# A change to a kernel

A Trainium2 kernel in raw Bass. Each change is traced through the code before it is run; then its result is given, and at the end why.

## The inputs

The reference program's inputs, by name, type and shape:

~~~text
L0_attn_x: float32 [4, 2048, 256]
L0_attn_in_proj_w: float32 [128, 256]
L0_attn_log_decay: float32 [64]
L0_attn_frequency: float32 [64]
L0_attn_coupling: float32 [4, 16, 16]
L0_attn_out_proj_w: float32 [256, 128]
L0_attn_gate_w: float32 [256, 256]
L0_attn_gate_b: float32 [256]
L0_attn_n1_g: float32 [256]
L0_attn_n1_b: float32 [256]
L0_attn_n2_g: float32 [256]
L0_attn_n2_b: float32 [256]
L0_attn_mlp_w1: float32 [1024, 256]
L0_attn_mlp_b1: float32 [1024]
L0_attn_mlp_w2: float32 [256, 1024]
L0_attn_mlp_b2: float32 [256]
L0_ffn_ln_gamma: float32 [256]
L0_ffn_ln_beta: float32 [256]
L0_ffn_fc1_q: int32 [256, 1024]
L0_ffn_fc1_scales: float32 [2, 1024]
L0_ffn_fc1_bias: float32 [1024]
L0_ffn_fc2_q: int32 [1024, 256]
L0_ffn_fc2_scales: float32 [8, 256]
L0_ffn_fc2_bias: float32 [256]
~~~

## The kernel

This version passes the check below. Parts that the changes do not touch are left out, as marked.

~~~python
from contextlib import ExitStack
import concourse.bass as bass
from concourse import mybir
F32 = mybir.dt.float32
F32R = mybir.dt.float32r
I32 = mybir.dt.int32
ALU = mybir.AluOpType
ACT = mybir.ActivationFunctionType
P = 128
EPS = 1e-5
ROUND_TO_INT = 12582912.0
ROUND_TO_13_BITS = 1536.0
INV_TWO_PI = 0.15915494309189535
TURN = 6.283185
def build(nc, x, in_proj_w, log_decay, frequency, coupling, out_proj_w, gate_w, gate_b, n1_g, n1_b,
          n2_g, n2_b, mlp_w1, mlp_b1, mlp_w2, mlp_b2, ln_gamma, ln_beta, fc1_q, fc1_scales, fc1_bias,
          fc2_q, fc2_scales, fc2_bias, out):
    B, T, D = x.shape
# ... lines 19 to 21 left out
    M = mlp_w1.shape[0]
    KT = D // P
    MT = M // P
    PAIRS = MT // 2
    GT = 512
    ST = GT // P
# ... lines 28 to 30 left out
    assert K2 == P and GT == 512 and D == 256 and fc1_q.shape == (D, M) and fc1_scales.shape[0] == KT
# ... lines 32 to 34 left out
    with ExitStack() as ctx:
        def sb(name, shape, dt=F32):
            return ctx.enter_context(nc.sbuf_tensor(name, shape, dt))
        def sem(name):
            return ctx.enter_context(nc.semaphore(name))
# ... lines 40 to 42 left out
        wup_hi, wup_lo = (sb(f"wup_{h}", [P, KT, M], F32R) for h in ("hi", "lo"))
        wdown_hi, wdown_lo = (sb(f"wdown_{h}", [P, MT, D], F32R) for h in ("hi", "lo"))
        fup_hi, fup_lo = (sb(f"fup_{h}", [P, KT, M], F32R) for h in ("hi", "lo"))
        fdown_hi, fdown_lo = (sb(f"fdown_{h}", [P, MT, D], F32R) for h in ("hi", "lo"))
# ... lines 47 to 58 left out
        rest = (("n2_g", n2_g, KT), ("gamma", ln_gamma, KT), ("beta", ln_beta, KT), ("b1", mlp_b1, MT),
                ("fb1", fc1_bias, MT))
        NEARLY, NREST = (sum(n for _, _, n in batch) for batch in (early, rest))
        NROW = NEARLY + NREST
        early_rows, rest_rows = sb("early_rows", [NEARLY, P]), sb("rest_rows", [NREST, P])
        vec_cols = sb("vec_cols", [P, NROW])
# ... lines 65 to 69 left out
        def col(name, k=0):
            return vec_cols[:, cols[name][0] + k:cols[name][0] + k + 1]
        eps_tile = sb("eps_tile", [P, ST])
        dots = sb("dots", [P, 1 + KT + MT])
        beta_bias = dots[:, 0:1]
# ... lines 75 to 80 stand in the diff
        xn = sb("xn", [P, ST, D])
        xT_hi, xT_lo = (sb(f"xT_{h}", [P, KT, GT], F32R) for h in ("hi", "lo"))
        rot = sb("rot", [P, 2, GT])
        scanned = sb("scanned", [P, GT])
        turned_hi, turned_lo = (sb(f"turned_{h}", [P, GT], F32R) for h in ("hi", "lo"))
        gate = sb("gate", [P, ST, D])
        mid = sb("mid", [P, 4, ST * D])
        x1, x1b, x2n = (mid[:, k, :].rearrange("p (t d) -> p t d", d=D) for k in range(3))
        hid = mid[:, 3, :].rearrange("p (m n) -> p m n", n=GT)
# ... lines 90 to 112 left out
                self.done = sem(f"{name}_done")
                self.partsd = sem(f"{name}_partsd")
                self.ratiod = sem(f"{name}_ratiod")
        st_x, st_1, st_2, st_y, st_z = (Stat(n, d) for n, d in
                                        (("sx", True), ("s1", False), ("s2", False), ("sy", True), ("sz", False)))
        raw_w1 = [tab[:, 2 * GT:4 * GT].rearrange("p (c d) -> p c d", d=D) for tab in (cos_t, sin_t)]
        def w1_rows(c):
            return raw_w1[c // ST][:, c % ST, :]
        raw_w2 = mid[:, 2:4, :]
        flat = late[:, :, :].rearrange("p a b -> p (a b)")
        raw_in = flat[:, 0:D]
        raw_gate = flat[:, 2 * D:2 * D + KT * D].rearrange("p (e d) -> p e d", d=D)
        raw_out = flat[:, 4 * D:5 * D].rearrange("p (e k) -> p e k", k=P)
        outT = flat[:, 5 * D:6 * D]
        junk = rot[:, 1, 0:D]
        gate_fan = flat[:, 7 * D:8 * D].rearrange("p (e q) -> p e q", q=P)
        TAB = GT + GB
        tab = [flat[:, 8 * D + k * TAB:8 * D + (k + 1) * TAB] for k in range(3)]
        starts = sb("starts", [P, 2, GB])
        ffn_up = sb("ffn_up", [P, KT * M])
        ffn_scale = late[:, 0:2, :].rearrange("p a b -> p (a b)")
        ffn_down = late[:, 2:4, :].rearrange("p a b -> p (a b)")
        ps_hid = ctx.enter_context(nc.psum_tensor("ps_hid", [P, 2, 2, GT], F32))
        ps_acc = ctx.enter_context(nc.psum_tensor("ps_acc", [P, ST, D], F32))
# ... lines 137 to 139 left out
        bc_in = sem("bc_in")
        rest_in = sem("rest_in")
        rest_bc_in = sem("rest_bc_in")
        small_in = sem("small_in")
        coup_lower = sem("coup_lower")
# ... lines 145 to 150 stand in the diff
        ident_zero = sem("ident_zero")
        dve_setup = sem("dve_setup")
        cols_ps, cols_done = sem("cols_ps"), sem("cols_done")
        prep_T = sem("prep_T")
        prep_hi = sem("prep_hi")
        prep_lo = sem("prep_lo")
        outT_done = sem("outT_done")
        fan_done = sem("fan_done")
        gate_bias_made = sem("gate_bias_made")
# ... lines 160 to 164 left out
        centred = sem("centred")
        deq_done = sem("deq_done")
        fhi_done = sem("fhi_done")
        flo_done = sem("flo_done")
        fbias_ps = sem("fbias_ps")
        up_bias_made = sem("up_bias_made")
        fup_bias_made = sem("fup_bias_made")
# ... lines 172 to 193 left out
        act_done = sem("act_done")
# ... lines 195 to 207 left out
        def step(i, s):
            if isinstance(i, int) and (i == 0 or i == G):
# ... lines 210 to 213 left out
        class Stages:
            def __init__(self, front=True, mlp=True, ffn=True, final=True, next_stat=True,
                         turn_y=0, turn=1, beta=2, gate=3, out=4, norm=6, turn2=7, close=2):
                self.front, self.mlp, self.ffn, self.final, self.next_stat = front, mlp, ffn, final, next_stat
# ... lines 218 to 220 left out
            def slots(self):
                return [s for s in range(SLOTS) if (self.mlp if s < PAIRS else self.ffn)]
        def stages(i):
            on = dict(front=i + 1 < G, mlp=0 <= i < G, ffn=1 <= i <= G, final=2 <= i, next_stat=i + 2 < G)
# ... lines 225 to 242 left out
        def _(sp):
            def load_x(n, par):
                sp.dma_start(x_in[:, par, :, :], x_rows[n]).then_inc(x_loaded, 16)
            def rows(dst, batch, loaded):
                a = 0
                for _, vec, n in batch:
                    if vec.shape[0] == n * P:
                        sp.dma_start(dst[a:a + n, :], vec.rearrange("(k p) -> k p", p=P)).then_inc(loaded, 16)
                    else:
                        for half in range(2):
                            sp.dma_start(dst[a:a + 1, half * K:(half + 1) * K],
                                         vec.rearrange("(a k) -> a k", a=1)).then_inc(loaded, 16)
                    a += n
            load_x(0, 0)
            rows(early_rows, early, rows_in)
            sp.dma_start(vec_bc[:, 0, :], n1_b.partition_broadcast(P)).then_inc(bc_in, 16)
            w1_parts = mlp_w1.rearrange("(a c p) d -> a p c d", a=2, p=P)
            for half in range(2):
                sp.dma_start(raw_w1[half], w1_parts[half]).then_inc(w1_in, 16)
            rows(rest_rows, rest, rest_in)
            for k, vec in enumerate((n2_b, mlp_b2, fc2_bias)):
                sp.dma_start(vec_bc[:, 1 + k, :], vec.partition_broadcast(P)).then_inc(rest_bc_in, 16)
            sp.dma_start(raw_w2, mlp_w2.rearrange("(e p) m -> p e m", p=P)).then_inc(w2_in, 16)
            sp.wait_ge(st_x.agg, 1)
            load_x(1, 1)
            sp.dma_start(ffn_up[:, :].bitcast(I32).rearrange("p (k m) -> p k m", m=M),
                         fc1_q.rearrange("(k p) m -> p k m", p=P)).then_inc(q1_in, 16)
# ... lines 270 to 282 stand in the diff
                    sp.dma_start(out_rows[i - 2], zb).then_inc(stored, 16)
                if on.mlp and on.next_stat:
                    sp.wait_ge(y_done, i + 1)
                    sp.dma_start(x_in[:, par, :, :], x_rows[i + 2]).then_inc(x_loaded, 16)
            run(sp, iteration)
            sp.wait_ge(stored, 16 * G)
        @block.gpsimd
        def _(pool):
            nc.gpsimd.memset(ident[:], 0.0).then_inc(ident_zero, 1)
            pool.wait_ge(ident_zero, 1)
            nc.gpsimd.affine_select(out=ident[:], in_=ident[:], compare_op=ALU.not_equal, fill=1.0, base=0,
                                    pattern=[[-1, P]], channel_multiplier=1).then_inc(const_made, 1)
            nc.gpsimd.memset(eps_tile[:], EPS).then_inc(const_made, 1)
            nc.gpsimd.memset(half_power[:, 0, :], -0.5).then_inc(const_made, 1)
            nc.gpsimd.memset(half_power[:, 1, :], 0.5).then_inc(const_made, 1)
# ... lines 298 to 310 stand in the diff
                last = nc.gpsimd.tensor_tensor(st.var[:, 0, :], st.mv[:, :, 1], eps_tile[:, :], ALU.add)
                if st.double:
                    last = nc.gpsimd.tensor_scalar(st.var[:, 1, :], st.mv[:, :, 1], 1.0 + EPS, EPS * EPS,
                                                   ALU.mult, ALU.add)
                last.then_inc(st.eps, 1)
                nc.gpsimd.tensor_scalar(st.neg[:, :], st.mv[:, :, 0], -1.0, 0.0, ALU.mult, ALU.add)
# ... lines 317 to 327 left out
            def free_x(n):
                def f():
                    if not isinstance(n, int) or n > 0:
# ... lines 331 to 333 left out
            def couple():
                blocks = coup[:, :].rearrange("p (h k) -> p h k", k=KH)
                pool.wait_ge(small_in, 16 * 5)
                nc.gpsimd.affine_select(out=blocks, in_=coup_raw[:, :].unsqueeze(1).to_broadcast([P, 2 * H, KH]),
                                        compare_op=ALU.is_ge, fill=0.0, base=0, pattern=[[-KH, 2 * H], [0, KH]],
                                        channel_multiplier=1).then_inc(coup_lower, 1)
                pool.wait_ge(coup_lower, 1)
# ... lines 341 to 354 stand in the diff
                        if not isinstance(i, int) or i > 2:
                            pool.wait_ge(z_scaled, i - 2)
                    stat(st_z, i - 2, free_z)
                    pool.wait_ge(y_shift_done, i - 1)
                    pool.wait_ge(st_z.done, i - 1)
                    nc.gpsimd.tensor_tensor(st_z.neg[:, :], st_z.shift[:, :], y_shift[par][:, :],
                                            ALU.add).then_inc(z_shift, 1)
                    pool.wait_ge(z_scaled, i - 1)
                    nc.gpsimd.tensor_tensor(zb, zb, y[par], ALU.add).then_inc(out_done, 1)
                if on.front:
                    def free_1():
                        if not isinstance(i, int) or i >= 0:
                            pool.wait_ge(x2n_done, i + 1)
                    stat(st_1, i + 1, free_1)
                if on.mlp:
                    def free_2():
                        if not isinstance(i, int) or i > 0:
# ... lines 372 to 375 left out
                    def free_y():
                        if not isinstance(i, int) or i > 0:
# ... lines 378 to 380 left out
                if isinstance(i, int) and i == -1:
                    stat(st_x, 1, free_x(1))
                if on.front:
                    pool.wait_ge(x1_done, i + 2)
                    if on.mlp:
                        pool.wait_ge(y_done, i + 1)
                    if isinstance(i, int) and i == -1:
                        pool.wait_ge(rest_bc_in, 16 * 3)
                    nc.gpsimd.tensor_tensor(x1b, x1, over_rows(mlp_b2_bc), ALU.add).then_inc(x1b_done, 1)
# ... lines 390 to 396 stand in the diff
            def transpose(dst, src):
                k = src.partition_size()
# ... lines 399 to 405 stand in the diff
            for k in range(KT):
                transpose(staged(0)[:, k * P:(k + 1) * P], raw_in[:, k * P:(k + 1) * P])
            for k in range(KT):
                for e in range(KT):
# ... lines 410 to 415 left out
            def finish_small_weights():
# ... lines 417 to 420 left out
                for e in range(KT):
                    last = nc.tensor.matmul(ps_acc[:, 1, e * P:(e + 1) * P], gate_fan[:, e, :], ident[:],
                                            start=True, stop=True)
                last.then_inc(gate_bias_ps, 1)
            def turn_rest_rows():
                pe.wait_ge(rest_in, 16 * 5)
                transpose(ps_acc[:, 2, 0:NREST], rest_rows[:, :]).then_inc(cols_ps, 1)
            def turn_up_weights(k):
                pe.wait_ge(w1_in, 32)
                pe.wait_ge(prep_hi, 1 if k == 0 else 3)
                pe.wait_ge(prep_lo, 1 if k == 0 else 2)
                for c in range(MT):
                    last = transpose(staged(k)[:, c * P:(c + 1) * P], w1_rows(c)[:, k * P:(k + 1) * P])
                last.then_inc(prep_T, 1)
            def turn_down_weights(half):
                pe.wait_ge(w2_in, 16)
                pe.wait_ge(prep_hi, 2 if half == 0 else 4)
                pe.wait_ge(prep_lo, 3 + half)
                for c in range(MT // 2):
                    for e in range(KT):
                        a = e * M + (half * MT // 2 + c) * P
                        last = transpose(staged(half)[:, (KT * c + e) * P:(KT * c + e + 1) * P],
                                         raw_w2.rearrange("p a b -> p (a b)")[:, a:a + P])
# ... lines 444 to 453 stand in the diff
                for k in range(KT):
                    for t in range(ST):
                        last = transpose(ps_aux[:, k, t * P:(t + 1) * P], src[:, t, k * P:(k + 1) * P])
                last.then_inc(done, 1)
# ... lines 458 to 461 left out
            def rows_product(dst, t, a_hi, a_lo, w_hi, w_lo, first, final):
                return three(dst[:, t, :], a_hi, a_lo, w_hi, w_lo, start=first and t % 2 == 0, stop=final,
                             skip_group_check=True)
            def up(i, s):
                k = step(i, s)
                w_hi, w_lo, a_hi, a_lo = (wup_hi, wup_lo, x1T_hi, x1T_lo) if s < PAIRS else (fup_hi, fup_lo, yT_hi, yT_lo)
                if s == 0:
# ... lines 469 to 483 stand in the diff
                    m = 2 * (s % PAIRS) + h
                    for c in range(KT):
                        last = three(ps_hid[:, s % 2, h, :], w_hi[:, c, m * P:(m + 1) * P],
                                     w_lo[:, c, m * P:(m + 1) * P], a_hi[:, c, :], a_lo[:, c, :],
                                     start=(c == 0), stop=(c == KT - 1))
                last.then_inc(up_done, 1)
            def down(i, s):
                k = step(i, s)
# ... lines 492 to 499 stand in the diff
                    if isinstance(i, int) and i == G:
# ... lines 501 to 506 stand in the diff
                    m = 2 * (s % PAIRS) + h
                    for t in range(ST):
                        tile = slice(t * P, (t + 1) * P)
                        last = rows_product(ps_acc, t, hid_hi[:, s % 2, h, tile], hid_lo[:, s % 2, h, tile],
                                            w_hi[:, m, :], w_lo[:, m, :], first and h == 0, final and h == 1)
                last.then_inc(down_done, 1)
            def iteration(i, par, on):
                n = i + 1
                first = isinstance(i, int) and i == -1
                second = isinstance(i, int) and i == 0
# ... lines 517 to 520 left out
                def turns(place):
                    if place == on.turn_y and on.ffn:
                        if isinstance(i, int) and i == G:
# ... lines 524 to 526 left out
                    if place == on.turn and on.front:
                        if on.ffn:
                            pe.wait_ge(yT_hid, i)
                            pe.wait_ge(yT_lod, i)
                        if isinstance(i, int) and i == 0:
# ... lines 532 to 535 left out
                        if first:
                            turn_rest_rows()
                            turn_up_weights(0)
                    if place == on.beta and on.front:
# ... lines 540 to 545 left out
                        if first:
                            finish_small_weights()
                for s in range(SLOTS):
# ... lines 549 to 560 left out
                    if s == on.out and on.front:
# ... lines 562 to 564 left out
                        for t in range(ST):
                            tile = slice(t * P, (t + 1) * P)
                            last = rows_product(aux_rows, t, turned_hi[:, tile], turned_lo[:, tile],
                                                wout_hi[:, :], wout_lo[:, :], True, True)
                        last.then_inc(out_ps, 1)
# ... lines 570 to 575 stand in the diff
                    if s == 0 and on.final:
                        if not isinstance(i, int) or i != G:
                            down(i - 1, SLOTS - 1)
                    elif s > 0 and s - 1 in on.slots():
# ... lines 580 to 586 stand in the diff
            def scaled(dst, src, scale=1.0, bias=0.0):
                return nc.scalar.activation(dst, src, ACT.Identity, scale=scale, bias=bias)
            def staged(b):
                return ps_hid[:, b, :, :].rearrange("p a n -> p (a n)")
            act.dma_start(raw_in, in_proj_w).then_inc(small_in, 16)
            act.dma_start(raw_gate, gate_w.rearrange("(e p) d -> p e d", p=P)).then_inc(small_in, 16)
            act.dma_start(raw_out, out_proj_w.rearrange("(e p) k -> p e k", p=P)).then_inc(small_in, 16)
# ... lines 594 to 600 stand in the diff
                act.wait_ge(prep_T, 1)
                for k in range(KT):
                    scaled(win_hi[:, k, :], staged(0)[:, k * P:(k + 1) * P], col("n1_g", k))
                    last = scaled(wgate_hi[:, k, :], staged(0)[:, GT + k * D:GT + (k + 1) * D], col("n1_g", k))
                last.then_inc(prep_hi, 1)
# ... lines 606 to 611 left out
            def out_weights():
                act.wait_ge(prep_T, 4)
                scaled(wout_hi[:, :], staged(1)[:, GT:GT + D]).then_inc(prep_hi, 1)
            def up_weights(k):
                act.wait_ge(cols_done, 2)
                act.wait_ge(prep_T, 3 if k == 0 else 5)
                scaled(wup_hi[:, k, :], staged(k), col("n2_g", k)).then_inc(prep_hi, 1)
            def down_weights(half):
# ... lines 620 to 625 stand in the diff
                    last = scaled(fup_hi[:, k, :], ffn_up[:, k * M:(k + 1) * M], col("gamma", k))
                last.then_inc(fhi_done, 1)
            def ffn_down_weights():
                act.wait_ge(deq_done, 2)
                scaled(fdown_hi[:, :, :].rearrange("p c d -> p (c d)"), ffn_down, 0.5).then_inc(fhi_done, 1)
            def norm_rows(dst, src, st, done):
                for t in range(ST):
                    last = scaled(dst[:, t, :], src[:, t, :], st.r[:, t:t + 1], st.shift[:, t:t + 1])
                last.then_inc(done, 1)
            def high(dst, done):
                scaled(dst[:, :, :].rearrange("p a n -> p (a n)"),
                       ps_aux[:, :, :].rearrange("p a n -> p (a n)")).then_inc(done, 1)
            def activate(i, s):
                k = step(i, s)
                bias = up_bias if s < PAIRS else fup_bias
                act.wait_ge(up_done, k + 1)
                if not isinstance(k, int) or k >= 1:
                    act.wait_ge(lo_done, k)
                if not isinstance(k, int) or k >= 2:
                    act.wait_ge(down_done, k - 1)
                for h in range(2):
                    m = 2 * (s % PAIRS) + h
                    nc.scalar.activation(hid[:, h, :], ps_hid[:, s % 2, h, :], ACT.Silu, bias=bias[:, m:m + 1])
                    last = nc.scalar.activation(hid_hi[:, s % 2, h, :], ps_hid[:, s % 2, h, :], ACT.Silu,
                                                bias=bias[:, m:m + 1])
                last.then_inc(act_done, 1)
            def iteration(i, par, on):
                n = i + 1
                first = isinstance(i, int) and i == -1
                second = isinstance(i, int) and i == 0
                third = isinstance(i, int) and i == 1
                def norm_x():
                    act.wait_ge(st_x.done, n + 1)
                    if not isinstance(n, int) or n >= 1:
                        act.wait_ge(x1_done, n)
                    norm_rows(xn, x_in[:, 1 - par, :, :], st_x, xn_done)
                def turns(place):
                    if place == on.turn_y and on.ffn:
                        act.wait_ge(yT_ps, i)
                        high(yT_hi, yT_hid)
                        if third:
                            norm_x()
                    if place == on.turn and on.front:
                        act.wait_ge(xT_ps, n + 1)
                        high(xT_hi, xT_hid)
                        if first:
# ... lines 672 to 677 stand in the diff
                        act.wait_ge(zb_done, m)
                    norm_rows(yn, y[p], st_y, yn_done)
                if second:
                    norm_x()
                for s in range(SLOTS):
                    turns(s - 0.5)
                    if s == 0 and second:
# ... lines 685 to 688 left out
                    if s == PAIRS and isinstance(i, int) and i == 1:
                        act.wait_ge(fup_bias_made, 1)
                    if s in on.slots():
                        activate(i, s)
                    if s == 0 and on.ffn and not third:
                        turns(s)
                    if s == 0 and on.front and not second and not third:
                        norm_x()
                        if first:
# ... lines 698 to 705 stand in the diff
                        act.wait_ge(z_shift, i - 1)
                        for t in range(ST):
                            last = scaled(zb[:, t, :], zb[:, t, :], st_z.r[:, t:t + 1], st_z.neg[:, t:t + 1])
                        last.then_inc(z_scaled, 1)
                    if s == on.gate and on.front:
                        act.wait_ge(back_done, n + 1)
                        scaled(turned_hi[:, :], rot[:, 0, :]).then_inc(turned_hid, 1)
                        act.wait_ge(gate_pre, n + 1)
                        nc.scalar.activation(gate[:, :, :], gate[:, :, :], ACT.Tanh, scale=0.5).then_inc(gate_done, 1)
# ... lines 715 to 724 stand in the diff
                        norm_y(i, par)
            run(act, iteration)
        @block.vector
        def _(dve):
            made = [0]
# ... lines 730 to 733 left out
            def staged(b):
                return ps_hid[:, b, :, :].rearrange("p a n -> p (a n)")
            def stats(st, src, n):
                if not isinstance(n, int) or n >= 1:
# ... lines 738 to 750 left out
            nc.vector.tensor_copy(vec_cols[:, 0:NEARLY], ps_acc[:, 0, 0:NEARLY]).then_inc(cols_done, 1)
            dve.wait_ge(cols_done, 1)
            turns, whole, coarse, fine = (tiny[:, k:k + 1] for k in range(4))
            link(nc.vector.tensor_scalar(turns, col("frequency"), INV_TWO_PI, None, ALU.mult))
            link(nc.vector.tensor_scalar(whole, turns, ROUND_TO_INT, -ROUND_TO_INT, ALU.add, ALU.add))
            link(nc.vector.tensor_tensor(turns, turns, whole, ALU.subtract))
            link(nc.vector.tensor_scalar(coarse, turns, ROUND_TO_13_BITS, -ROUND_TO_13_BITS, ALU.add, ALU.add))
            link(nc.vector.tensor_tensor(fine, turns, coarse, ALU.subtract))
            def dot(k, src, vec):
                link(nc.vector.tensor_tensor_reduce(out=junk, in0=src, in1=vec, scale=1.0, scalar=0.0,
                                                    op0=ALU.mult, op1=ALU.add, accum_out=dots[:, k:k + 1]))
# ... lines 762 to 769 left out
            dve.wait_ge(prep_hi, 1)
            for k in range(KT):
                low(win_lo[:, k, :], staged(0)[:, k * P:(k + 1) * P], col("n1_g", k), win_hi[:, k, :])
                low(wgate_lo[:, k, :], staged(0)[:, GT + k * D:GT + (k + 1) * D], col("n1_g", k),
                    wgate_hi[:, k, :], prep_lo if k == KT - 1 else None)
            def small_sums():
                for e in range(KT):
# ... lines 777 to 783 stand in the diff
                last.then_inc(fan_done, 1)
                dve.wait_ge(prep_T, 2)
                nc.vector.tensor_scalar(outT, staged(1)[:, 0:D], 0.5, None, ALU.mult).then_inc(outT_done, 1)
            def gate_bias_rows():
                dve.wait_ge(gate_bias_ps, 1)
                nc.vector.tensor_copy(gate_bias[:], ps_acc[:, 1, 0:D]).then_inc(gate_bias_made, 1)
                dve.wait_ge(gate_bias_made, 1)
            def rest_columns():
                dve.wait_ge(cols_ps, 2)
                nc.vector.tensor_copy(vec_cols[:, NEARLY:NROW], ps_acc[:, 2, 0:NREST]).then_inc(cols_done, 1)
                dve.wait_ge(cols_done, 2)
            def tables():
                pos = cos_t[:, 0:TAB]
                link(nc.vector.tensor_scalar(tab[0], pos, coarse, None, ALU.mult))
                link(nc.vector.tensor_scalar(tab[1], tab[0], ROUND_TO_INT, -ROUND_TO_INT, ALU.add, ALU.add))
                link(nc.vector.tensor_tensor(tab[0], tab[0], tab[1], ALU.subtract))
                link(nc.vector.scalar_tensor_tensor(out=tab[0], in0=pos, scalar=fine, in1=tab[0],
                                                    op0=ALU.mult, op1=ALU.add))
                link(nc.vector.tensor_scalar(tab[1], tab[0], ROUND_TO_INT, -ROUND_TO_INT, ALU.add, ALU.add))
                nc.vector.tensor_tensor(tab[2], tab[0], tab[1], ALU.subtract).then_inc(tables_arg, 1)
                dve.wait_ge(tables_arg, 1)
                link(nc.vector.tensor_scalar(tab[0], tab[0], 0.25, None, ALU.add))
                link(nc.vector.tensor_scalar(tab[1], tab[0], ROUND_TO_INT, -ROUND_TO_INT, ALU.add, ALU.add))
                nc.vector.tensor_tensor(tab[0], tab[0], tab[1], ALU.subtract).then_inc(tables_arg, 1)
            def decay_table():
                dve.wait_ge(decay_tanh, 1)
                link(nc.vector.tensor_scalar(tiny[:, 6:7], tiny[:, 5:6], 0.5, 0.5, ALU.mult, ALU.add))
                link(nc.vector.tensor_scalar(decay[:], decay[:], tiny[:, 6:7], None, ALU.add))
            def out_weights():
                dve.wait_ge(prep_hi, 3)
                low(wout_lo[:, :], staged(1)[:, GT:GT + D], 1.0, wout_hi[:, :], prep_lo)
            def up_weights(k):
                dve.wait_ge(prep_hi, 2 if k == 0 else 4)
                low(wup_lo[:, k, :], staged(k), col("n2_g", k), wup_hi[:, k, :], prep_lo)
            def up_biases():
                dve.wait_ge(w1_in, 32)
                dve.wait_ge(rest_bc_in, 16 * 3)
                for m in range(MT):
                    dot(1 + KT + m, w1_rows(m), n2_b_bc)
                a = cols["b1"][0]
                nc.vector.tensor_tensor(up_bias[:], dots[:, 1 + KT:], vec_cols[:, a:a + MT],
                                        ALU.add).then_inc(up_bias_made, 1)
            def down_weights(half):
                dve.wait_ge(prep_hi, 5 + half)
                part = slice(half * MT // 2, (half + 1) * MT // 2)
                low(wdown_lo[:, part, :].rearrange("p c d -> p (c d)"), staged(half), 1.0,
                    wdown_hi[:, part, :].rearrange("p c d -> p (c d)"), prep_lo)
# ... lines 831 to 834 left out
            def later_table(q):
# ... lines 836 to 844 left out
                link(nc.vector.scalar_tensor_tensor(out=sin_t[:, part], in0=s0, scalar=c, in1=rot[:, 1, :],
                                                    op0=ALU.mult, op1=ALU.add))
            def ffn_up_weights():
                dve.wait_ge(fhi_done, 1)
                for k in range(KT):
                    low(fup_lo[:, k, :], ffn_up[:, k * M:(k + 1) * M], col("gamma", k), fup_hi[:, k, :],
                        flo_done if k == KT - 1 else None)
# ... lines 852 to 858 stand in the diff
                low(fdown_lo[:, :, :].rearrange("p c d -> p (c d)"), ffn_down, 0.5,
                    fdown_hi[:, :, :].rearrange("p c d -> p (c d)"), flo_done)
            def wide(buf):
                return buf.rearrange("p a n -> p (a n)")
            def low_of_aux(dst, hi, done):
                nc.vector.tensor_tensor(wide(dst[:, :, :]), wide(ps_aux[:, :, :]),
                                        wide(hi[:, :, :]).bitcast(F32), ALU.subtract).then_inc(done, 1)
            def low_of_hidden(i, s):
                k = step(i, s)
                dve.wait_ge(act_done, k + 1)
                if not isinstance(k, int) or k >= 2:
# ... lines 870 to 873 left out
            def iteration(i, par, on):
                n = i + 1
                first = isinstance(i, int) and i == -1
                second = isinstance(i, int) and i == 0
                third = isinstance(i, int) and i == 1
                def recur():
                    if isinstance(n, int):
# ... lines 881 to 887 left out
                    nc.vector.scalar_tensor_tensor(out=rot[:, 0, :], in0=ps_aux[:, 0, :], scalar=beta_bias,
                                                   in1=cos_t[:, table], op0=ALU.add, op1=ALU.mult)
                    for to, of in halves:
                        last = nc.vector.scalar_tensor_tensor(
                            out=rot[to, 1, :], in0=ps_aux[of, 0, :], scalar=beta_bias[of, :],
                            in1=sin_t[of, table], op0=ALU.add, op1=ALU.mult)
                    last.then_inc(rot_done, 1)
                    if second:
                        low_of_hidden(0, 0)
                    dve.wait_ge(rot_done, n + 1)
                    nc.vector.tensor_tensor(rot[:, 0, :], rot[:, 0, :], rot[:, 1, :],
                                            ALU.add).then_inc(turned_in, 1)
                    if isinstance(n, int) and n == 0:
# ... lines 901 to 907 left out
                    nc.vector.tensor_tensor_scan(scanned[:], decay[:], rot[:, 0, :], start, ALU.mult,
                                                 ALU.add).then_inc(scan_done, 1)
# ... lines 910 to 920 left out
                def turns(place):
                    if place == on.turn_y and on.ffn:
                        dve.wait_ge(yT_hid, i)
                        low_of_aux(yT_lo, yT_hi, yT_lod)
                    if place == on.turn and on.front:
                        dve.wait_ge(xT_hid, n + 1)
                        low_of_aux(xT_lo, xT_hi, xT_lod)
                        if first:
# ... lines 929 to 935 left out
                def add_y(m, p):
# ... lines 937 to 939 left out
                    for t in range(ST):
                        last = nc.vector.scalar_tensor_tensor(
                            out=y[p][:, t, :], in0=x1b[:, t, :], scalar=st_2.r[:, t:t + 1],
                            in1=x_in[:, p, t, :], op0=ALU.mult, op1=ALU.add)
# ... lines 944 to 949 left out
                    stats(st_x, x_in[:, p, :, :], m + 2)
                for s in range(SLOTS):
                    turns(s - 0.5)
                    if s == 0 and second:
# ... lines 954 to 959 stand in the diff
                        low_of_hidden(i, s)
                    if s == 0 and third:
# ... lines 962 to 968 stand in the diff
                    if s == 0 and on.final:
                        dve.wait_ge(down_done, step(i - 1, SLOTS - 1) + 1)
                        nc.vector.tensor_tensor(zb, ps_acc[:, :, :], zb, ALU.add).then_inc(z_done, 1)
                        dve.wait_ge(z_done, i - 1)
                        if not isinstance(i, int) or i > 2:
                            dve.wait_ge(z_scaled, i - 2)
# ... lines 975 to 982 stand in the diff
                        dve.wait_ge(turned_hid, n + 1)
                        nc.vector.tensor_tensor(turned_lo[:, :], rot[:, 0, :], turned_hi[:, :].bitcast(F32),
                                                ALU.subtract).then_inc(turned_lod, 1)
                        dve.wait_ge(gate_ps, n + 1)
                        if first:
                            gate_bias_rows()
                        nc.vector.tensor_tensor(gate[:, :, :], aux_rows, over_rows(gate_bias[:]),
# ... lines 990 to 997 stand in the diff
                        nc.vector.scalar_tensor_tensor(out=gate[:, :, :], in0=gate[:, :, :], scalar=1.0,
                                                       in1=aux_rows, op0=ALU.add, op1=ALU.mult).then_inc(gated, 1)
                        if second:
                            low_of_hidden(i, s)
                    if s == 4 and on.mlp:
                        dve.wait_ge(down_done, step(i, PAIRS - 1) + 1)
                        dve.wait_ge(x1b_done, i + 1)
                        nc.vector.tensor_tensor(x1b, ps_acc[:, :, :], x1b, ALU.add).then_inc(x2_done, 1)
                    if s == on.turn2 and second:
                        low_of_x1T()
                    if s == on.out and on.front:
                        dve.wait_ge(st_x.ratiod, n + 1)
                        dve.wait_ge(gated, n + 1)
                        if on.mlp:
                            dve.wait_ge(x1b_done, n)
                            dve.wait_ge(x2n_done, n)
                        for t in range(ST):
                            last = nc.vector.scalar_tensor_tensor(
                                out=x1[:, t, :], in0=xn[:, t, :], scalar=st_x.ratio[:, t:t + 1],
                                in1=gate[:, t, :], op0=ALU.mult, op1=ALU.add)
                        last.then_inc(x1_done, 1)
                        dve.wait_ge(x1_done, n + 1)
                        stats(st_1, x1, n)
                        if first:
                            dve.wait_ge(x_loaded, 16 * 2)
# ... lines 1023 to 1036 stand in the diff
                        for t in range(ST):
                            last = nc.vector.scalar_tensor_tensor(
# ... lines 1039 to 1050 stand in the diff
                        stats_of_next(i, par)
            run(dve, iteration)
_INS = ["L0_attn_x", "L0_attn_in_proj_w", "L0_attn_log_decay", "L0_attn_frequency", "L0_attn_coupling",
        "L0_attn_out_proj_w", "L0_attn_gate_w", "L0_attn_gate_b", "L0_attn_n1_g", "L0_attn_n1_b",
        "L0_attn_n2_g", "L0_attn_n2_b", "L0_attn_mlp_w1", "L0_attn_mlp_b1", "L0_attn_mlp_w2", "L0_attn_mlp_b2",
# ... lines 1056 to 1072 left out
~~~

## The check

Each version is built for the chip and then run in the instruction-level simulator with its race detector on. The run must end, and the outputs must be finite and agree with the reference within bounds. A version can fail by a data race, a semaphore race, a deadlock, NaN or inf, wrong values, a read of memory that it has not written, or a refusal by the build. The simulator fills memory that was never written with NaN and refuses most reads of bytes that still belong to an earlier tile.

## Change 1, to the kernel above

~~~diff
--- before.py
+++ after.py
@@ -75,6 +75,7 @@
         gate_col = sb("gate_col", [P, KT])
         up_bias = sb("up_bias", [P, MT])
         fup_bias = sb("fup_bias", [P, MT])
+        zero_point = sb("zero_point", [P, 1])
         tiny = sb("tiny", [P, 8])
         fc2_half = sb("fc2_half", [P, D])
         x_in = sb("x_in", [P, 2, ST, D])
@@ -145,6 +146,7 @@
         coup_made = sem("coup_made")
         w1_in, w2_in = sem("w1_in"), sem("w2_in")
         q1_in, q2_in = sem("q1_in"), sem("q2_in")
+        scales1_in, scales2_in = sem("scales1_in"), sem("scales2_in")
         x_loaded = sem("x_loaded")
         stored = sem("stored")
         const_made = sem("const_made")
@@ -270,13 +272,13 @@
             sp.wait_ge(prep_T, 4)
             sp.wait_ge(gate_bias_ps, 1)
             sp.dma_start(ffn_scale.rearrange("p (k m) -> p k m", m=M),
-                         fc1_scales.partition_broadcast(P)).then_inc(q1_in, 16)
+                         fc1_scales.partition_broadcast(P)).then_inc(scales1_in, 16)
             sp.wait_ge(tables_sin, 2)
             sp.dma_start(ffn_down.bitcast(I32).rearrange("p (c d) -> p c d", d=D),
                          fc2_q.rearrange("(c p) d -> p c d", p=P)).then_inc(q2_in, 16)
             sp.wait_ge(deq_done, 1)
             sp.dma_start(ffn_scale.rearrange("p (c d) -> p c d", d=D),
-                         fc2_scales.partition_broadcast(P)).then_inc(q2_in, 16)
+                         fc2_scales.partition_broadcast(P)).then_inc(scales2_in, 16)
             def iteration(i, par, on):
                 if on.final:
                     sp.wait_ge(out_done, i - 1)
@@ -298,13 +300,14 @@
             nc.gpsimd.memset(carry_mask[:, 0:1], 0.0).then_inc(const_made, 1)
             nc.gpsimd.memset(carry_mask[:, 1:GB], 1.0).then_inc(const_made, 1)
             nc.gpsimd.memset(tiny[:, 4:5], -TURN).then_inc(const_made, 1)
+            nc.gpsimd.memset(zero_point[:, :], -128.0).then_inc(const_made, 1)
             nc.gpsimd.iota(cos_t[:, 0:GT], pattern=[[1, GT]], base=0, channel_multiplier=0,
                            allow_small_or_imprecise_dtypes=True).then_inc(const_made, 1)
             nc.gpsimd.iota(cos_t[:, GT:TAB], pattern=[[GT, GB]], base=0, channel_multiplier=0,
                            allow_small_or_imprecise_dtypes=True).then_inc(const_made, 1)
-            pool.wait_ge(const_made, 9)
+            pool.wait_ge(const_made, 10)
             nc.gpsimd.memset(tiny[K:K2, 4:5], TURN).then_inc(const_made, 1)
-            pool.wait_ge(const_made, 10)
+            pool.wait_ge(const_made, 11)
             def stat(st, n, free):
                 pool.wait_ge(st.agg, n + 1)
                 free()
@@ -341,14 +344,13 @@
                 nc.gpsimd.affine_select(out=blocks, in_=blocks, compare_op=ALU.is_ge, fill=0.0, base=KH - 1,
                                         pattern=[[KH, 2 * H], [0, KH]],
                                         channel_multiplier=-1).then_inc(coup_made, 1)
-            def dequantise(k, w, loaded):
-                pool.wait_ge(loaded, 32)
-                nc.gpsimd.tensor_scalar(w, w.bitcast(I32), -128.0, 0.0, ALU.add, ALU.add).then_inc(centred, 1)
+            def dequantise(k, w, scales_in):
                 pool.wait_ge(centred, k + 1)
+                pool.wait_ge(scales_in, 16)
                 nc.gpsimd.tensor_tensor(w, w, ffn_scale, ALU.mult).then_inc(deq_done, 1)
             stat(st_x, 0, free_x(0))
             couple()
-            dequantise(0, ffn_up[:, :], q1_in)
+            dequantise(0, ffn_up[:, :], scales1_in)
             def iteration(i, par, on):
                 if on.final:
                     def free_z():
@@ -390,7 +392,7 @@
                 if on.next_stat and not (isinstance(i, int) and i == -1):
                     stat(st_x, i + 2, free_x(i + 2))
                 if isinstance(i, int) and i == -1:
-                    dequantise(1, ffn_down, q2_in)
+                    dequantise(1, ffn_down, scales2_in)
             run(pool, iteration)
         @block.tensor
         def _(pe):
@@ -399,7 +401,7 @@
                 return nc.tensor.transpose(dst, src, ident[0:k, 0:k])
             def staged(b):
                 return ps_hid[:, b, :, :].rearrange("p a n -> p (a n)")
-            pe.wait_ge(const_made, 10)
+            pe.wait_ge(const_made, 11)
             pe.wait_ge(rows_in, 16 * 6)
             transpose(ps_acc[:, 0, 0:NEARLY], early_rows[:, :]).then_inc(cols_ps, 1)
             pe.wait_ge(small_in, 16 * 5)
@@ -444,10 +446,11 @@
                 last.then_inc(prep_T, 1)
             def ffn_bias():
                 pe.wait_ge(deq_done, 1)
-                pe.wait_ge(act_done, 3)
+                pe.wait_ge(cols_done, 2)
+                pe.wait_ge(gate_bias_made, 1)
                 for m in range(MT):
                     for k in range(KT):
-                        last = nc.tensor.matmul(ps_hid[:, 0, 0, m:m + 1], ffn_up[:, k * M + m * P:k * M + (m + 1) * P],
+                        last = nc.tensor.matmul(ps_acc[:, 0, m:m + 1], ffn_up[:, k * M + m * P:k * M + (m + 1) * P],
                                                 col("beta", k), start=(k == 0), stop=(k == KT - 1))
                 last.then_inc(fbias_ps, 1)
             def turn_rows(src, done):
@@ -469,15 +472,16 @@
                     pe.wait_ge(x1T_hid, i + 1)
                     pe.wait_ge(x1T_lod, i + 1)
                     if isinstance(i, int) and i == 0:
-                        pe.wait_ge(prep_hi, 6)
-                        pe.wait_ge(prep_lo, 6)
-                if isinstance(i, int) and i == 1 and s == 0:
-                    pe.wait_ge(fup_bias_made, 1)
+                        pe.wait_ge(prep_hi, 5)
+                        pe.wait_ge(prep_lo, 5)
+                if s == 1 and isinstance(i, int) and i == 0:
+                    pe.wait_ge(prep_hi, 6)
+                    pe.wait_ge(prep_lo, 6)
                 if s == PAIRS:
                     pe.wait_ge(yT_hid, i)
                     pe.wait_ge(yT_lod, i)
                     if isinstance(i, int) and i == 1:
-                        pe.wait_ge(flo_done, 2)
+                        pe.wait_ge(flo_done, 1)
                 if not isinstance(k, int) or k >= 2:
                     pe.wait_ge(act_done, k - 1)
                 for h in range(2):
@@ -492,8 +496,9 @@
                 w_hi, w_lo = (wdown_hi, wdown_lo) if s < PAIRS else (fdown_hi, fdown_lo)
                 first, final = s % PAIRS == 0, s % PAIRS == PAIRS - 1
                 if isinstance(i, int) and i == 0 and s == 0:
-                    pe.wait_ge(cols_done, 2)
-                    pe.wait_ge(gate_bias_made, 1)
+                    pe.wait_ge(fup_bias_made, 1)
+                    pe.wait_ge(prep_hi, 6)
+                    pe.wait_ge(prep_lo, 6)
                 if s == 0 and (not isinstance(i, int) or i >= 2):
                     pe.wait_ge(z_done, i - 1)
                 if s == PAIRS:
@@ -501,6 +506,8 @@
                         pe.wait_ge(z_done, i - 1)
                     else:
                         pe.wait_ge(x2_done, i + 1)
+                    if isinstance(i, int) and i == 1:
+                        pe.wait_ge(flo_done, 2)
                 pe.wait_ge(act_done, k + 1)
                 pe.wait_ge(lo_done, k + 1)
                 for h in range(2):
@@ -570,6 +577,7 @@
                         if first:
                             turn_up_weights(1)
                             turn_down_weights(0)
+                            ffn_bias()
                             turn_down_weights(1)
                     if s == on.turn2 and on.front and not second:
                         turn_x2n()
@@ -580,7 +588,6 @@
                         down(i, s - 1)
                     if s == on.turn2 and second:
                         turn_x2n()
-                        ffn_bias()
             run(pe, iteration)
         @block.scalar
         def _(act):
@@ -594,7 +601,7 @@
             for part in range(2):
                 act.dma_start(coup_raw[part * K:(part + 1) * K, :],
                               coupling.rearrange("h j k -> (h j) k")).then_inc(small_in, 16)
-            act.wait_ge(const_made, 10)
+            act.wait_ge(const_made, 11)
             nc.scalar.activation(tiny[:, 7:8], eps_tile[:, 0:1], ACT.Silu)
             def small_weights():
                 act.wait_ge(cols_done, 1)
@@ -620,6 +627,9 @@
                 act.wait_ge(prep_T, 6 + half)
                 scaled(wdown_hi[:, half * MT // 2:(half + 1) * MT // 2, :].rearrange("p c d -> p (c d)"),
                        staged(half)).then_inc(prep_hi, 1)
+            def centre(w, loaded):
+                act.wait_ge(loaded, 16)
+                scaled(w, w.bitcast(I32), 1.0, zero_point[:, :]).then_inc(centred, 1)
             def ffn_up_weights():
                 act.wait_ge(deq_done, 1)
                 for k in range(KT):
@@ -672,6 +682,7 @@
                             up_weights(0)
                             tables()
                             out_weights()
+                            centre(ffn_up[:, :], q1_in)
                 def norm_y(m, p):
                     act.wait_ge(st_y.done, m + 1)
                     if not isinstance(m, int) or m >= 1:
@@ -698,8 +709,6 @@
                             small_weights()
                     if s > 0:
                         turns(s)
-                    if s == 0 and second:
-                        ffn_up_weights()
                     if s == 1 and third:
                         norm_y(0, 0)
                     if s == on.close and on.final:
@@ -715,10 +724,13 @@
                         if first:
                             up_weights(1)
                             down_weights(0)
-                            down_weights(1)
+                            centre(ffn_down, q2_in)
+                            ffn_up_weights()
                     if s == on.norm and on.front:
                         act.wait_ge(st_1.done, n + 1)
                         norm_rows(x2n, x1, st_1, x2n_done)
+                        if first:
+                            down_weights(1)
                         if second:
                             ffn_down_weights()
                     if s == 7 and on.mlp and not second:
@@ -777,7 +789,7 @@
                     dot(1 + e, raw_gate[:, e, :], n1_b_bc)
                 a = cols["gate_b"][0]
                 link(nc.vector.tensor_tensor(gate_col[:], dots[:, 1:1 + KT], vec_cols[:, a:a + KT], ALU.add))
-                dve.wait_ge(const_made, 10)
+                dve.wait_ge(const_made, 11)
                 for e in range(KT):
                     last = nc.vector.tensor_scalar(gate_fan[:, e, :], ident[:], 0.0, gate_col[:, e:e + 1],
                                                    ALU.mult, ALU.add)
@@ -852,7 +864,7 @@
             def ffn_up_bias():
                 dve.wait_ge(fbias_ps, 1)
                 b = cols["fb1"][0]
-                nc.vector.tensor_tensor(fup_bias[:], ps_hid[:, 0, 0, 0:MT], vec_cols[:, b:b + MT],
+                nc.vector.tensor_tensor(fup_bias[:], ps_acc[:, 0, 0:MT], vec_cols[:, b:b + MT],
                                         ALU.add).then_inc(fup_bias_made, 1)
             def ffn_down_weights():
                 dve.wait_ge(fhi_done, 2)
@@ -954,6 +966,8 @@
                         later_table(1)
                     if s == 0 and third:
                         add_y(0, 0)
+                        ffn_up_weights()
+                        ffn_down_weights()
                     if s == on.turn2 and on.front and not second:
                         low_of_x1T()
                     if s in on.slots() and not (second and s in (0, on.out)):
@@ -962,7 +976,6 @@
                         stats_of_y(0, 0)
                     if s == 1 and third:
                         stats_of_next(0, 0)
-                    if s == 2 and third:
                         later_table(2)
                     if s == 0:
                         turns(s)
@@ -975,8 +988,6 @@
                         stats(st_z, zb, i - 2)
                     if s > 0:
                         turns(s)
-                    if s == 3 and third:
-                        ffn_down_weights()
                     if s == on.gate and on.front:
                         if first:
                             out_weights()
@@ -990,8 +1001,6 @@
                                                 ALU.add).then_inc(gate_pre, 1)
                         if first:
                             up_weights(0)
-                        if second:
-                            ffn_up_weights()
                     if s == on.out and on.front:
                         dve.wait_ge(gate_done, n + 1)
                         dve.wait_ge(out_ps, n + 1)
@@ -1023,14 +1032,12 @@
                             stats(st_x, x_in[:, 1, :, :], 1)
                             up_weights(1)
                             down_weights(0)
-                            down_weights(1)
                     if s == 5 and on.mlp:
                         dve.wait_ge(x2_done, i + 1)
                         stats(st_2, x1b, i)
                         if second:
-                            ffn_up_bias()
                             link(nc.vector.tensor_scalar(fc2_half[:], fc2_b_bc, 0.5, None, ALU.mult))
-                    if s == 5 and on.ffn:
+                    if s == (6 if third else 5) and on.ffn:
                         dve.wait_ge(st_y.ratiod, i)
                         if on.final:
                             dve.wait_ge(stored, 16 * (i - 1))
@@ -1039,12 +1046,14 @@
                                 out=zb[:, t, :], in0=yn[:, t, :], scalar=st_y.ratio[:, t:t + 1],
                                 in1=fc2_half[:], op0=ALU.mult, op1=ALU.add)
                         last.then_inc(zb_done, 1)
-                    if s == 5 and on.mlp and not second:
+                    if s == (6 if third else 5) and on.mlp and not second:
                         add_y(i, par)
                     if s == 6 and on.mlp and not second:
                         stats_of_y(i, par)
                     if s == 7 and first:
+                        down_weights(1)
                         up_biases()
+                        ffn_up_bias()
                     if s == 7 and third:
                         later_table(3)
                     if s == 7 and on.next_stat and not first and not second:
~~~

### Trace

1. The hunks in order.
 - New `zero_point` [P,1], new semaphores `scales1_in` and `scales2_in`.
 - SP: the scale loads move to those semaphores, so `q1_in` and `q2_in` end at 16.
 - Pool: one memset more; `const_made` goes from 9/10 to 10/11. `dequantise` loses the centring and waits `centred`, then its scales.
 - PE: `const_made` 11; `ffn_bias` writes `ps_acc[:, 0, m]` instead of `ps_hid` and waits `cols_done` 2 and `gate_bias_made` 1; `up` waits 5 at slot 0, 6 at slot 1; `flo_done` is split; `down` at i=0 waits `fup_bias_made` and 6; the `ffn_bias` call moves to iteration -1 between the two `turn_down_weights` calls.
 - ACT: new `centre` on `ffn_up` and `ffn_down`; `ffn_up_weights` moves to iteration -1; `down_weights(1)` moves behind `norm_rows(x2n, ...)`.
 - DVE: `fup_bias` reads `ps_acc`; `ffn_up_weights`, `ffn_down_weights`, `down_weights(1)`, `ffn_up_bias` and a `zb` step move.

2. `const_made`. Pool increments: affine_select 1, `eps_tile` 2, `half_power` 3 and 4, `carry_mask` 5 and 6, `tiny` 7, `zero_point` 8, two iotas 9 and 10. The wait of 10 covers all of them; the partition memset of `tiny` gives 11. ACT reads `zero_point` only after `act.wait_ge(const_made, 11)`. Closed.

3. Centring. `scaled(w, w.bitcast(I32), 1.0, zero_point[:, :])` computes 1.0*q - 128 in place, element over the same element, on an SBUF operand with a [P,1] pointer bias. `q1_in` reaches 16 from one DMA, and ACT waits 16. Pool then waits `centred` 1 and `scales1_in` 16 before multiplying. For k=1 it waits `centred` 2 and `scales2_in` 16; the second scale load is issued after `sp.wait_ge(deq_done, 1)`, so `ffn_scale` is no longer being read. Each DMA has its own semaphore, so no partial count can meet a wait.

4. Is there a cycle through `dequantise(0)`, which blocks Pool before its iteration -1? It needs `centred` 1 from ACT at `on.turn`, after `up_weights(0)`, `tables()` and `out_weights()`. These need `prep_T` 3 and 4 from PE and `tables_arg` from DVE; in the printed lines none needs Pool's iteration. `st_x` for n=0 is done earlier on Pool. The second `centre` needs `q2_in` 16, which SP issues after `tables_sin` 2. No cycle is found.

5. `ffn_bias` in `ps_acc`. A row of `ps_acc` is 256 fp32, 1 KiB, so rows 0 and 1 share a 2 KiB bank and rows 2 and 3 the next. Earlier readers are the early columns (before `cols_done` 1), the gate bias (`gate_bias_made` 1) and the rest columns (`cols_done` 2). PE waits for all of them. For m = 0, 3, 7: k=0 starts and clears the bank's bits, k=1 adds to the same column, then the next m begins. The Trainium skill's PSUM page says that a start clears bits and not data, so finished columns stay. DVE reads after `fbias_ps` 1, and the next PE write there is `down(0, 0)`, which waits `fup_bias_made` 1. Closed.

6. Weight staging counts. `prep_hi`: small 1, up0 2, out 3, up1 4, down0 5, down1 6. `prep_lo`: small 1, out 2, up0 3, up1 4, down0 5, down1 6. `up(0, 0)` writes `ps_hid` 0, last held by down0, and waits 5 and 5; `up(0, 1)` writes `ps_hid` 1, held by down1, and waits 6 and 6. The weights `wdown` are read by `down`, which waits 6. Closed.

7. ffn weights. DVE runs up then down in iteration 1 at slot 0, giving `flo_done` 1 and 2. PE waits 1 in `up` at `PAIRS` and 2 in `down` at `PAIRS`. `fhi_done` 1 comes from ACT in iteration -1 and 2 in iteration 0. These agree.

8. The moved ACT `down_weights(1)`. In the old order ACT ran `down_weights(1)`, which does `act.wait_ge(prep_T, 6 + half)`, that is 7, and later `norm_rows(x2n, x1, st_1, x2n_done)`. In the new order the norm comes first. What memory is `x2n`? `x1, x1b, x2n = (mid[:, k, :] ...)`, so it is `mid[:, 2, :]`, 1024 floats. And `raw_w2 = mid[:, 2:4, :]`: the same bytes hold the raw down weights for e=0.

9. Who still reads them? `turn_down_weights(1)` with e=0 and c=0..3 reads a = (4 + c)*128, columns 512 to 1023 of `mid[:, 2, :]`, and raises `prep_T` to 7. On PE it now also stands behind `ffn_bias`, which waits `deq_done` 1, and it waits `prep_hi` 4 and `prep_lo` 4. The ACT norm overwrites all 1024 columns for t=0..3.

10. Does another wait order the two? ACT's waits before the norm are `prep_T` 5 and 6, `q2_in` 16, `deq_done` 1 and `st_1.done` 1. `prep_T` 6 is raised by `turn_down_weights(0)`, before `ffn_bias`. `deq_done` comes from Pool and only releases `ffn_bias`. `st_1.done` follows DVE's `stats(st_1, x1, n)`, which DVE issues before its own `up_weights(1)`, and so before `prep_lo` 4 that PE needs. None of them follows `prep_T` 7. Slots of iteration -1 have no `activate`, since mlp and ffn are off, and the first wait for 7 is now after the norm's writes. The engines keep separate streams and, as the Trainium skill's overview states, synchronise only through semaphores; nothing here does.

11. Remaining places. `hid` is `mid[:, 3, :]`, also raw weights, but `activate(0, 0)` waits `up_done` 1, raised by a PE matmul after all the transposes, so it is safe. DVE's `down_weights(1)` at slot 7 waits `prep_hi` 6 from ACT's norm slot; PE's `turn_x2n` follows `turn_down_weights(1)` on PE. No deadlock appears.

12. Weighing. The counts, PSUM reuse and the new semaphores hold. The removed protection is the `prep_T` 7 wait ahead of the `x2n` write: ACT writes `mid[:, 2, 512:1024]` while PE may still read it as `raw_w2`. The accesses are unordered whatever the timing; wrong values would be only a possible consequence. The forecast is a data race in SBUF between ACT's norm and PE's transposes.

Verdict before the run: it fails with a data race (chance of passing: 6 in 100).

### Result

The version failed with a data race.

~~~text
RaceCondition: Single-core race (core 0)
READ(mid) without proper synchronization with prior op WRITE(mid) which is Activation instruction #31, but this READ is only synchronized with Activation instructions through #24.
Prior Instruction I-3111 : ACT Activation out=[dt.float32@mid_set+2560:[[4096, 128], [1, 256]]] in=[dt.float32@mid_set+512:[[4096, 128], [1, 256]], dt.float32@s1_shift_set+2:[[4, 128], [1, 1]], dt.float32@s1_r_set+2:[[4, 128], [1, 1]], 0] func=ActivationFunctionType.Identity 
Current Instruction I-669 :  PE Matmult wait:S[prep_lo]>=4 out=[dt.float32@ps_hid_set+1024:[[2048, 128], [1, 128]]] in=[dt.float32@ident_set:[[128, 128], [1, 128]], dt.float32@mid_set+2560:[[4096, 128], [1, 128]]] start_tensor_calc=True stop_tensor_calc=True is_transpose=True tile_size=(128, 128) tile_position=(0, 0) 
~~~

## Trying a fix

Step 10 found it. ACT's write at `mid_set+2560` is the `t=2` block of `norm_rows(x2n, ...)`; PE I-669 reads the same columns as `raw_w2` in `turn_down_weights(1)`. The norm needs `prep_T` 7 first; waiting there keeps `down_weights(1)` behind it.

~~~diff
--- before.py
+++ after.py
@@ -729,4 +729,6 @@
                     if s == on.norm and on.front:
                         act.wait_ge(st_1.done, n + 1)
+                        if first:
+                            act.wait_ge(prep_T, 7)
                         norm_rows(x2n, x1, st_1, x2n_done)
                         if first:
~~~

`prep_T` 7 follows PE's last transpose from `raw_w2`, so all four norm writes come after those reads. PE needs `deq_done` 1, `prep_hi` 4 and `prep_lo` 4 to reach it; ACT's part is issued in the `on.out` slot, and DVE's `up_weights(1)` does not need `x2n`, so no cycle appears. The count 7 is already used by `down_weights(1)`. The remaining risk is a second race the first one hid, perhaps in left-out lines. Chance of passing: 86 in 100.

The patched version passed the check.

The run confirms that the wait ends the reported race and that the check finds no deadlock or further race; the patched version was not run on a chip. The patch cures the fault. It gives up the overlap of the norm with `ffn_bias` and PE's second half, also for `t=0` and `t=1`. The forecast's "ACT's part is issued in the `on.out` slot" is false: ACT's `up_weights(1)`, which raises `prep_hi` to 4, stands under `s == on.gate`, and `centre(ffn_up[:, :], q1_in)`, on which `deq_done` 1 rests, stands under `on.turn`. Both are still ahead of the new wait. By the printed lines only `t=2` and `t=3` write columns that `turn_down_weights(1)` reads; the columns of `t=0` and `t=1` were read before `prep_T` 6, for which ACT's `down_weights(0)` has already waited. The wait could therefore stand just before `t=2`; that version was not run.

## Why change 1 failed

The rule, from the message and the code: when one engine reads bytes and another overwrites them, a chain of semaphore waits has to order the two, whatever names the bytes go by. Before the change, ACT's `down_weights(1)` stood ahead of the norm and brought the wait for `prep_T` 7 with it.

A chip could go wrong here too: the Trainium skill's overview says engines synchronise only through semaphores, so activations could be transposed as weights (not run).

The trace in hindsight. The forecast of the trace was right. Steps 8 to 10 decided it.

Step 10 has two false statements that do not alter the finding. "`deq_done` comes from Pool and only releases `ffn_bias`": it also releases SP's second scale load and ACT's `ffn_up_weights`. "ACT's waits before the norm are `prep_T` 5 and 6, ..." omits, among others, `cols_done` 2, `back_done` 1 and `gate_pre` 1; the message, which syncs the pair only through Activation #24, settles that none ordered them.

Step 4 spoke only for printed lines; PE's and DVE's left-out lines remain unread there. The patched version's passing run shows no deadlock and no fault in the counts, PSUM reuse or `centre` under the check.

To carry over. When a block is moved later on an engine, list the waits that go with it and check every alias of the buffers that the code now running earlier overwrites, down to the columns still to be read.
